# A change to a kernel

A Trainium2 kernel in Tile for eight cores. Each change is traced through the code before it is run; then its result is given, and at the end why.

## The inputs

From the reference program:

~~~python
kernel_name = 'mk_sandwich_d1_jaxref_r4_ddaa05'
_drawn_inputs = setup_float32
def setup_float32(seed: int=0):
    np.random.seed(seed)
    _w = jnp.asarray
    def _L0_attn_setup():
        import jax, jax.numpy as jnp
        import numpy as np
        import math
        D_MODEL = 512
        N_HEADS = 16
        D_HEAD = 128
        BATCH = 2
        SEQ = 512
        key = jax.random.key(0)
        ks = jax.random.split(key, 5)
        std = 0.02
        x = jax.random.normal(ks[0], (BATCH, SEQ, D_MODEL), dtype=jnp.float32)
        W_Q = std * jax.random.normal(ks[1], (N_HEADS, D_HEAD, D_MODEL), dtype=jnp.float32)
        W_K = std * jax.random.normal(ks[2], (N_HEADS, D_HEAD, D_MODEL), dtype=jnp.float32)
        W_V = std * jax.random.normal(ks[3], (N_HEADS, D_HEAD, D_MODEL), dtype=jnp.float32)
        W_O = std * jax.random.normal(ks[4], (N_HEADS, D_MODEL, D_HEAD), dtype=jnp.float32)
        return {'x': x, 'W_Q': W_Q, 'W_K': W_K, 'W_V': W_V, 'W_O': W_O}
    _L0_attn_in = _L0_attn_setup()
    def _L0_ffn_setup():
        import jax, jax.numpy as jnp
        import numpy as np
        D_MODEL = 512
        HIDDEN = int(2 * D_MODEL * 4 / 3)
        def ternary_quant(w):
            s = jnp.mean(jnp.abs(w))
            q = jnp.clip(jnp.round(w / s), -1.0, 1.0) * s
            return w + jax.lax.stop_gradient(q - w)
        key = jax.random.key(0)
        k0, k1, k2, k3 = jax.random.split(key, 4)
        x = jax.random.normal(k0, (4, 1024, D_MODEL), dtype=jnp.float32)
        std_in = 1.0 / np.sqrt(D_MODEL)
        std_h = 1.0 / np.sqrt(HIDDEN)
        w1 = jax.random.uniform(k1, (HIDDEN, D_MODEL), jnp.float32, -std_in, std_in)
        w3 = jax.random.uniform(k2, (HIDDEN, D_MODEL), jnp.float32, -std_in, std_in)
        w2 = jax.random.uniform(k3, (D_MODEL, HIDDEN), jnp.float32, -std_h, std_h)
        return {'x': x, 'w1': w1, 'w3': w3, 'w2': w2}
    _L0_ffn_in = _L0_ffn_setup()
    _d = {'L0_attn_x': _L0_attn_in['x'], 'L0_attn_W_Q': _L0_attn_in['W_Q'], 'L0_attn_W_K': _L0_attn_in['W_K'], 'L0_attn_W_V': _L0_attn_in['W_V'], 'L0_attn_W_O': _L0_attn_in['W_O'], 'L0_ffn_w1': _L0_ffn_in['w1'], 'L0_ffn_w3': _L0_ffn_in['w3'], 'L0_ffn_w2': _L0_ffn_in['w2']}
    _x0 = _d['L0_attn_x']
    _d['L0_attn_x'] = jax.random.normal(jax.random.fold_in(jax.random.key(0), 1), (2, 1024, 512), dtype=_x0.dtype)
    del _x0
    return _d
def setup_float32(seed=0):
    import zlib
    import numpy as np
    out = dict(_drawn_inputs(seed))
    spreads = {}
    factors = {}
    for name, (base, spread) in spreads.items():
        noise = np.random.default_rng([zlib.crc32(name.encode()), seed]).standard_normal(out[name].shape)
        drawn = base * np.exp(spread * noise) if base else spread * noise
        out[name] = jnp.asarray(drawn.astype(out[name].dtype))
    for name, factor in factors.items():
        out[name] = (out[name] * factor).astype(out[name].dtype)
    return out
def setup_inputs():
    return {k: jnp.asarray(v).astype(jnp.bfloat16) for k, v in setup_float32(0).items()}
~~~

## The kernel

This version passes the check below.

~~~python
import functools
import math
import ml_dtypes
import numpy as np
from concourse import bass, mybir
F32 = mybir.dt.float32
BF16 = mybir.dt.bfloat16
ALU = mybir.AluOpType
ACTF = mybir.ActivationFunctionType
AX = mybir.AxisListType
D = 512
S = 1024
HID = 1365
HPC = 4
GROUPS = [list(range(8))]
EPS = 1e-5
NCH = 11
RANGE_LO = 1e-20
RANGE_HI = 1e20
CHUNKS = ((0, 512), (512, 256), (768, 256))
def input_shard_spec():
    heads = (("core_b", "hbm"), None, None)
    return {
        "L0_attn_W_Q": heads,
        "L0_attn_W_K": heads,
        "L0_attn_W_V": heads,
        "L0_attn_W_O": heads,
    }
def kernel(tc, ins, outs):
    nc = tc.nc
    out = outs[0]
    x_rows = ins["L0_attn_x"][:, :, :].flatten_outer_dims()
    wq, wk, wv, wo = (ins["L0_attn_W_" + n] for n in "QKVO")
    w1, w3, w2 = ins["L0_ffn_w1"], ins["L0_ffn_w3"], ins["L0_ffn_w2"]
    scale = 1.0 / math.sqrt(128)
    cst = np.zeros((128, 288), np.float32)
    cst[:, 0:128] = np.eye(128)
    for p in range(128):
        cst[p, 128 + (p // 64) * 16 + p % 16] = 1.0
    cst[:, 160:288] = np.triu(np.ones((128, 128)))
    ctable = nc.inline_tensor(cst.astype(ml_dtypes.bfloat16))
    mtab = np.ones((8, 48), np.float32)
    mtab[7, : 1360 - 1317] = 0.0
    mtable = nc.inline_tensor(mtab)
    with (
        tc.tile_pool(name="const", bufs=1) as cp,
        tc.tile_pool(name="work", bufs=2) as wp,
        tc.tile_pool(name="work3", bufs=3) as wp3,
        tc.tile_pool(name="natp", bufs=3) as npl,
        tc.tile_pool(name="xnp", bufs=4) as xp,
        tc.tile_pool(name="small", bufs=8) as sp,
        tc.tile_pool(name="ps_s", bufs=2, space=bass.MemoryType.PSUM) as ps_s,
        tc.tile_pool(name="ps_f", bufs=1, space=bass.MemoryType.PSUM) as ps_f,
        tc.tile_pool(name="ps_z", bufs=2, space=bass.MemoryType.PSUM) as ps_z,
        tc.tile_pool(name="ps_m", bufs=3, space=bass.MemoryType.PSUM) as ps_m,
    ):
        cc_t = cp.tile([128, 288], BF16, name="cc_t")
        nc.sync.dma_start(out=cc_t[:], in_=ctable[:, :])
        ident = cc_t[:, 0:128]
        sel = cc_t[:, 128:160]
        tri = cc_t[:, 160:288]
        nat = {}
        def load_w(n, w, eng):
            tl = npl.tile([128, HPC, D], BF16, name="nat")
            eng.dma_start(out=tl[:], in_=w[:, :, :].rearrange("h e d -> e h d"))
            nat[n] = tl
        with tc.manual_schedule(engines={mybir.EngineType.SP, mybir.EngineType.Activation}):
            load_w("q", wq, nc.sync)
            pid = nc.partition_id(engines=[mybir.EngineType.SP, mybir.EngineType.Activation])
            base = nc.snap((pid // 4) * 1024)
            xt2 = [cp.tile([128, 2, D], BF16, name=f"x{t2}") for t2 in range(4)]
            def load_x(t2, eng):
                eng.dma_start(out=xt2[t2][:],
                              in_=x_rows[bass.ds(base + t2 * 256, 256), :].rearrange("(t p) d -> p t d", p=128))
            load_x(0, nc.scalar)
            load_x(1, nc.scalar)
            load_w("k", wk, nc.scalar)
            load_x(2, nc.sync)
            load_x(3, nc.sync)
            load_w("v", wv, nc.sync)
            offA = nc.snap(pid * 176)
            offB = nc.s_assert_within(nc.snap(pid * 176 + 128 - (pid // 7) * 43), 0, HID - 48)
            nA = cp.tile([128, 2, D], BF16, name="nA")
            nB = cp.tile([48, 2, D], BF16, name="nB")
            for m, w in ((0, w1), (1, w3)):
                nc.sync.dma_start(out=nA[:, m], in_=w[bass.ds(offA, 128), :])
                nc.sync.dma_start(out=nB[:, m], in_=w[bass.ds(offB, 48), :])
            n2 = cp.tile([128, 4, 176], BF16, name="n2")
            with nc.allow_non_contiguous_dma("w2 column slices"):
                nc.sync.dma_start(out=n2[:, :, 0:128], in_=w2[:, bass.ds(offA, 128)].rearrange("(k p) r -> p k r", p=128))
                nc.sync.dma_start(out=n2[:, :, 128:176], in_=w2[:, bass.ds(offB, 48)].rearrange("(k p) r -> p k r", p=128))
                maskp = cp.tile([48, 1], F32, name="maskp")
                nc.sync.dma_start(out=maskp[:], in_=mtable[bass.ds(pid, 1), :].rearrange("o p -> p o"))
                maskf = cp.tile([128, 48], F32, name="maskf")
                nc.sync.dma_start(out=maskf[:], in_=mtable[bass.ds(pid, 1), :].to_broadcast([128, 48]))
            wonat = npl.tile([128, HPC, D], BF16, name="nat")
            for h in range(HPC):
                nc.sync.dma_start(out=wonat[:, h].rearrange("p (k e) -> p k e", k=4),
                                  in_=wo[h, :, :].rearrange("(k p) e -> p k e", p=128))
            xo = []
            for c, (s0, w) in enumerate(CHUNKS):
                J = w // 128
                t_ = cp.tile([32 * J, D], BF16, name=f"xo{c}")
                for j in range(J):
                    for b in range(2):
                        q = j * 32 + b * 16
                        nc.sync.dma_start(out=t_[q:q + 16, :],
                                          in_=x_rows[bass.ds(pid * 16 + (b * 1024 + s0 + j * 128), 16), :])
                xo.append(t_)
        ones32 = cp.tile([128, 128], F32, name="ones32")
        nc.vector.memset(ones32[:], 1.0)
        mhalf = cp.tile([128, 1], F32, name="mhalf")
        nc.vector.memset(mhalf[:], -0.5)
        eps_t = cp.tile([128, 1], F32, name="eps_t")
        nc.vector.memset(eps_t[:], EPS)
        def copy(i, o, a):
            if i % 2 == 0:
                nc.vector.tensor_copy(out=o, in_=a)
            else:
                nc.scalar.copy(out=o, in_=a)
        def stats(src, n=128):
            st = sp.tile([n, 6], F32, name="st")
            nc.vector.bn_stats(out=st[:], in_=src)
            mv = sp.tile([n, 2], F32, name="mv")
            nc.vector.bn_aggr(out=mv[:], in_=st[:])
            return mv
        def rsqrt(out, var, eps, n):
            p = var.shape[0]
            nc.gpsimd.tensor_scalar(out=out, in0=var, scalar1=eps, scalar2=None, op0=ALU.add)
            nc.gpsimd.tensor_tensor(out=out, in0=out, in1=mhalf[0:p, 0:1].to_broadcast([p, n]), op=ALU.pow)
        def ln_stats(src, eps, n):
            mv = stats(src, n)
            rstd = sp.tile([n, 1], F32, name="rstd")
            rsqrt(rstd[:], mv[:, 1:2], eps, 1)
            return mv, rstd
        def ln_add(dst, src, res, eps, tmp, n, on_act=False):
            mv, rstd = ln_stats(src, eps, n)
            if on_act:
                yield
                nmr = sp.tile([n, 1], F32, name="nmr")
                nc.vector.scalar_tensor_tensor(out=nmr[:], in0=mv[:, 0:1], scalar=-1.0, in1=rstd[:], op0=ALU.mult,
                                               op1=ALU.mult)
                nc.scalar.activation(out=tmp, in_=src, func=ACTF.Identity, scale=rstd[:], bias=nmr[:])
                yield
                nc.vector.tensor_tensor(out=dst, in0=tmp, in1=res, op=ALU.add)
            else:
                nc.vector.tensor_scalar(out=tmp, in0=src, scalar1=mv[:, 0:1], scalar2=None, op0=ALU.subtract)
                yield
                nc.vector.scalar_tensor_tensor(out=dst, in0=tmp, scalar=rstd[:], in1=res, op0=ALU.mult, op1=ALU.add)
        xnT = cp.tile([128, 4, S], BF16, name="xnT")
        wT = {n: cp.tile([128, 4, D], BF16, name=f"w{n}T") for n in "qkv"}
        nc.vector.memset(wT["v"][:, 0, :], 0.0)
        def weight_T(n, who):
            for k in range(4):
                pt = ps_m.tile([128, 4, 128], BF16, name="pm")
                for h in range(HPC):
                    nc.tensor.transpose(pt[:, h], nat[n][:, h, k * 128:(k + 1) * 128], ident)
                copy(who, wT[n][:, k, :], pt[:].rearrange("p h e -> p (h e)"))
        def x_stats(t):
            mv = sp.tile([128, 2], F32, name="mvx")
            st = sp.tile([128, 6], F32, name="st")
            nc.vector.bn_stats(out=st[:], in_=xt2[t // 2][:, t % 2])
            nc.vector.bn_aggr(out=mv[:], in_=st[:])
            rstd = sp.tile([128, 1], F32, name="rstdx")
            rsqrt(rstd[:], mv[:, 1:2], EPS, 1)
            return t, mv, rstd
        def x_norm(t, mv, rstd):
            xn = xp.tile([128, D], BF16, name="xn")
            nc.vector.tensor_scalar(out=xn[:], in0=xt2[t // 2][:, t % 2], scalar1=mv[:, 0:1], scalar2=rstd[:],
                                    op0=ALU.subtract, op1=ALU.mult)
            return t, xn
        def x_T(t, xn):
            pt = ps_m.tile([128, 4, 128], BF16, name="pm")
            for k in range(4):
                nc.tensor.transpose(pt[:, k], xn[:, k * 128:(k + 1) * 128], ident)
            copy(1, xnT[:, :, t * 128:(t + 1) * 128], pt[:])
        def warm(n):
            p = ps_f.tile([128, 512], F32, name="pf")
            for i in range(n):
                nc.tensor.matmul(p[:], lhsT=wT["v"][:, 0, 0:128], rhs=wT["v"][:, 0, :], start=True, stop=True)
        qT = cp.tile([128, HPC, S], BF16, name="qT")
        kT = cp.tile([128, HPC, S], BF16, name="kT")
        v_sb = cp.tile([128, 8, HPC, 129], BF16, name="v_sb")
        nc.gpsimd.memset(v_sb[:, :, :, 128:129], 1.0)
        def project(n, s0, w, h, who):
            dst = qT if n == "q" else kT
            G = 512 // w
            p = ps_m.tile([128, G, w], F32, name="pm")
            for g in range(G):
                for k in range(4):
                    nc.tensor.matmul(p[:, g], lhsT=wT[n][:, k, (h + g) * 128:(h + g + 1) * 128],
                                     rhs=xnT[:, k, s0:s0 + w], start=(k == 0), stop=(k == 3))
            copy(who, dst[:, h:h + G, s0:s0 + w], p[:])
        def project_v(t, who):
            p = ps_m.tile([128, 4, 128], F32, name="pm")
            for k in range(4):
                nc.tensor.matmul(p[:].rearrange("p h e -> p (h e)"), lhsT=xnT[:, k, t * 128:(t + 1) * 128],
                                 rhs=wT["v"][:, k, :], start=(k == 0), stop=(k == 3))
            copy(who, v_sb[:, t, :, 0:128], p[:])
        woT = cp.tile([128, HPC, D], BF16, name="woT")
        def out_weight_T(heads):
            for h in heads:
                pt = ps_m.tile([128, 4, 128], BF16, name="pm")
                for k in range(4):
                    nc.tensor.transpose(pt[:, k], wonat[:, h, k * 128:(k + 1) * 128], ident)
                copy(0, woT[:, h, :], pt[:].rearrange("p k d -> p (k d)"))
        zT = cp.tile([128, HPC, S], BF16, name="zT")
        rl_all = cp.tile([128, 8, HPC], F32, name="rl_all")
        def attend(c):
            s0, w = CHUNKS[c]
            J = w // 128
            mb = s0 // 128
            nm = mb + J
            segs, banks, off = {}, [], 0
            order = list(range(mb)) + [mb + j for j in range(J)]
            if J == 4:
                order = list(range(mb)) + [mb, mb + 1, mb + 3, mb + 2]
            cur, used = [], 0
            for m in order:
                st = max(0, (m - mb) * 128)
                width = w - st
                if used + width > 512:
                    banks.append((cur, off, used))
                    off, cur, used = off + used, [], 0
                cur.append((m, st, used, width))
                segs[m] = (off + used, st)
                used += width
            banks.append((cur, off, used))
            total = off + used
            zn = cp.tile([128, J, HPC, 128], BF16, name=f"zn{J}")
            pTs, zs = {}, {}
            def score(h, b):
                if b == 0:
                    pTs[h] = wp.tile([128, total], BF16, name="pT")
                pT = pTs[h]
                cur, off, used = banks[b]
                sc = ps_s.tile([128, 512], F32, name="sc")
                for m, st, o, width in cur:
                    nc.tensor.matmul(sc[:, o:o + width], lhsT=kT[:, h, m * 128:(m + 1) * 128],
                                     rhs=qT[:, h, s0 + st:s0 + w], start=True, stop=True)
                nc.scalar.activation(out=pT[:, off:off + used], in_=sc[:, 0:used], func=ACTF.Exp, scale=scale)
                for m, st, o, width in cur:
                    if m >= mb:
                        d = pT[:, off + o:off + o + 128]
                        nc.vector.tensor_tensor(out=d, in0=d, in1=tri, op=ALU.mult)
            def mix(h, j):
                pT, jp, jj = pTs[h], j // 2, j % 2
                if jj == 0:
                    zs[h, jp] = ps_z.tile([128, 512], F32, name="z")
                z = zs[h, jp][:, 0:258].rearrange("p (j e) -> p j e", j=2)
                last = mb + j
                for m in range(last + 1):
                    o, st = segs[m]
                    o += j * 128 - st
                    nc.tensor.matmul(z[:, jj], lhsT=pT[:, o:o + 128], rhs=v_sb[:, m, h, :],
                                     start=(m == 0), stop=(m == last))
                if jj == 1:
                    rl = rl_all[:, mb + jp * 2:mb + jp * 2 + 2, h]
                    nc.vector.reciprocal(out=rl, in_=z[:, :, 128])
                    nc.vector.tensor_tensor(out=zn[:, jp * 2:jp * 2 + 2, h], in0=z[:, :, 0:128],
                                            in1=rl.unsqueeze(2).to_broadcast([128, 2, 128]), op=ALU.mult)
            def flip(j):
                pt = ps_m.tile([128, 4, 128], BF16, name="pm")
                for h in range(HPC):
                    nc.tensor.transpose(pt[:, h], zn[:, j, h], ident)
                copy(j, zT[:, :, s0 + j * 128:s0 + (j + 1) * 128], pt[:])
            steps = [functools.partial(score, 0, b) for b in range(len(banks))]
            for h in range(HPC):
                a = [functools.partial(score, h + 1, b) for b in range(len(banks))] if h + 1 < HPC else []
                z_ = [functools.partial(mix, h, j) for j in range(J)]
                while a or z_:
                    if a:
                        steps.append(a.pop(0))
                    if z_ and len(z_) >= len(a):
                        steps.append(z_.pop(0))
            return steps, [functools.partial(flip, j) for j in range(J)]
        cnt = cp.tile([1, 4], F32, name="cnt")
        cnt_all = cp.tile([1, 8, 4], F32, name="cnt_all")
        bad = cp.tile([1, 1], mybir.dt.int32, name="bad")
        def check_range():
            cc = hold["cc"]
            ok = cp.tile([128, 32], F32, name="ok")
            okc = sp.tile([128, 1], F32, name="okc")
            flat = rl_all[:].rearrange("p t h -> p (t h)")
            nc.vector.tensor_scalar(out=ok[:], in0=flat, scalar1=RANGE_LO, scalar2=None, op0=ALU.is_ge)
            nc.vector.scalar_tensor_tensor(out=ok[:], in0=flat, scalar=RANGE_HI, in1=ok[:], op0=ALU.is_le,
                                           op1=ALU.mult, accum_out=okc[:])
            yield
            p = ps_m.tile([1, 1], F32, name="pm")
            nc.tensor.matmul(p[:], lhsT=ones32[:, 0:1], rhs=okc[:], start=True, stop=True)
            yield
            nc.vector.tensor_copy(out=cnt[:], in_=p[:].to_broadcast([1, 4]))
            inc = cc.remote_dma_broadcast_einops(cnt_all[:], cnt[:], remote_sem=cc.sems[8], repeat="R p c -> S p R c")
            cc.wait_inc(cc.sems[8], inc, acquire=[cnt_all[:]], expected_ns=2000)
        def range_flag():
            tot = sp.tile([1, 1], F32, name="okt")
            nc.vector.tensor_reduce(out=tot[:], in_=cnt_all[:, :, 0], axis=AX.X, op=ALU.add)
            nc.vector.tensor_scalar(out=bad[:], in0=tot[:], scalar1=8.0 * 4096 - 0.5, scalar2=None, op0=ALU.is_lt)
            return nc.values_load(bad[0:1, 0:1], min_val=0, max_val=1)
        def attend_max(t):
            L = 128 * (t + 1)
            neg = wp.tile([128, 704], BF16, name="junk")[:, 0:128]
            nc.vector.tensor_tensor(out=neg, in0=ident, in1=tri, op=ALU.subtract)
            nc.vector.tensor_scalar(out=neg, in0=neg, scalar1=1e30, scalar2=None, op0=ALU.mult)
            zn = cp.tile([128, 4, HPC, 128], BF16, name="zn4")[:, 0]
            for h in range(HPC):
                scs = []
                mx = sp.tile([128, 2], F32, name="mx")
                nb = sp.tile([128, 1], F32, name="nb")
                l = sp.tile([128, 2], F32, name="l2")
                nc.vector.memset(l[:], 0.0)
                n = (L + 511) // 512
                for i in range(n):
                    w = min(512, L - i * 512)
                    sc = ps_s.tile([128, 512], F32, name="sc")
                    nc.tensor.matmul(sc[:, 0:w], lhsT=qT[:, h, t * 128:(t + 1) * 128],
                                     rhs=kT[:, h, i * 512:i * 512 + w], start=True, stop=True)
                    if i == n - 1:
                        nc.vector.tensor_tensor(out=sc[:, w - 128:w], in0=sc[:, w - 128:w], in1=neg, op=ALU.add)
                    nc.vector.tensor_reduce(out=mx[:, i:i + 1], in_=sc[:, 0:w], axis=AX.X, op=ALU.max)
                    scs.append((sc, w))
                nc.vector.tensor_reduce(out=nb[:], in_=mx[:, 0:n], axis=AX.X, op=ALU.max)
                nc.vector.tensor_scalar(out=nb[:], in0=nb[:], scalar1=-scale, scalar2=None, op0=ALU.mult)
                P = wp.tile([128, S], BF16, name="pT")
                for i, (sc, w) in enumerate(scs):
                    nc.scalar.activation(out=P[:, i * 512:i * 512 + w], in_=sc[:, 0:w], func=ACTF.Exp, bias=nb[:],
                                         scale=scale, accum_out=l[:, i:i + 1])
                rl = sp.tile([128, 1], F32, name="rlm")
                nc.vector.tensor_reduce(out=rl[:], in_=l[:], axis=AX.X, op=ALU.add)
                nc.vector.reciprocal(out=rl[:], in_=rl[:])
                PT = wp.tile([128, S], BF16, name="pT")
                for m0 in range(0, t + 1, 4):
                    n = min(4, t + 1 - m0)
                    pt = ps_m.tile([128, 4, 128], BF16, name="pm")
                    for m in range(n):
                        nc.tensor.transpose(pt[:, m], P[:, (m0 + m) * 128:(m0 + m + 1) * 128], ident)
                    nc.vector.tensor_copy(out=PT[:, m0 * 128:(m0 + n) * 128], in_=pt[:, 0:n].rearrange("p m q -> p (m q)"))
                z = ps_z.tile([128, 512], F32, name="z")
                for m in range(t + 1):
                    nc.tensor.matmul(z[:, 0:128], lhsT=PT[:, m * 128:(m + 1) * 128], rhs=v_sb[:, m, h, 0:128],
                                     start=(m == 0), stop=(m == t))
                nc.vector.tensor_scalar(out=zn[:, h], in0=z[:, 0:128], scalar1=rl[:], scalar2=None, op0=ALU.mult)
            pt = ps_m.tile([128, 4, 128], BF16, name="pm")
            for h in range(HPC):
                nc.tensor.transpose(pt[:, h], zn[:, h], ident)
            nc.vector.tensor_copy(out=zT[:, :, t * 128:(t + 1) * 128], in_=pt[:])
        sends = {}
        def out_project(c, j):
            s0, w = CHUNKS[c]
            if j == 0:
                sends[c] = npl.tile([128, w // 128, D], BF16, name="nat")
            p = ps_m.tile([128, 512], F32, name="pm")
            for h in range(HPC):
                nc.tensor.matmul(p[:], lhsT=zT[:, h, s0 + j * 128:s0 + (j + 1) * 128], rhs=woT[:, h, :],
                                 start=(h == 0), stop=(h == HPC - 1))
            copy(j, sends[c][:, j], p[:])
        def trade(c):
            recv = recvs[c]
            cc = hold["cc"]
            inc = cc.remote_dma_broadcast_einops(recv[:], sends[c][:], remote_sem=cc.sems[2 + c],
                                                 rearrange="R (S a) j d -> S (R a) j d")
            cc.wait_inc(cc.sems[2 + c], inc, acquire=[recv[:]], expected_ns=2500)
            return recv
        def exchange(c):
            for j in range(CHUNKS[c][1] // 128):
                out_project(c, j)
            return trade(c)
        fw = {}
        def ffn_sums():
            nc.vector.tensor_tensor(out=n2[:, :, 128:176], in0=n2[:, :, 128:176],
                                    in1=maskf[:].unsqueeze(1).to_broadcast([128, 4, 48]), op=ALU.mult)
            asum = cp.tile([128, 4], F32, name="asum")
            asumB = cp.tile([48, 2], F32, name="asumB")
            junk = wp.tile([128, 704], BF16, name="junk")
            for m in range(2):
                nc.scalar.activation(out=junk[0:48, 0:512], in_=nB[:, m], func=ACTF.Abs, scale=maskp[:],
                                     accum_out=asumB[:, m:m + 1])
            nc.vector.tensor_reduce(out=asum[:, 0:2], in_=nA[:], axis=AX.X, op=ALU.add, apply_absolute_value=True)
            nc.scalar.activation(out=junk[:], in_=n2[:].rearrange("p k r -> p (k r)"), func=ACTF.Abs,
                                 accum_out=asum[:, 2:3])
            nc.vector.tensor_tensor(out=asum[0:48, 0:2], in0=asum[0:48, 0:2], in1=asumB[:], op=ALU.add)
            hold["asum"] = asum
        def ffn_total():
            asum = hold["asum"]
            pm = ps_m.tile([1, 3], F32, name="pm")
            nc.tensor.matmul(pm[:], lhsT=ones32[:, 0:1], rhs=asum[:, 0:3], start=True, stop=True)
            tot_mine = cp.tile([1, 4], F32, name="tot_mine")
            nc.gpsimd.memset(tot_mine[:], 0.0)
            nc.vector.tensor_copy(out=tot_mine[:, 0:3], in_=pm[:])
            cc = hold["cc"]
            inc = cc.remote_dma_broadcast_einops(tot_all[:], tot_mine[:], remote_sem=cc.sems[0], repeat="R p c -> S p R c")
            cc.wait_inc(cc.sems[0], inc, acquire=[tot_all[:]], expected_ns=2000)
        def ffn_scales():
            tot = cp.tile([1, 4], F32, name="tot")
            nc.vector.tensor_reduce(out=tot[:], in_=tot_all[:].rearrange("p r c -> p c r"), axis=AX.X, op=ALU.add)
            yield
            pm2 = ps_m.tile([128, 4], F32, name="pm")
            nc.tensor.matmul(pm2[:], lhsT=ones32[0:1, :], rhs=tot[:], start=True, stop=True)
            yield
            s_all = cp.tile([128, 3], F32, name="s_all")
            nc.vector.tensor_scalar(out=s_all[:], in0=pm2[:, 0:3], scalar1=1.0 / (HID * D), scalar2=None, op0=ALU.mult)
            inv_s = cp.tile([128, 3], F32, name="inv_s")
            nc.vector.reciprocal(out=inv_s[:], in_=s_all[:])
            inv_sB = cp.tile([48, 2], F32, name="inv_sB")
            nc.vector.tensor_scalar(out=inv_sB[:], in0=inv_s[0:48, 0:2], scalar1=maskp[:], scalar2=None, op0=ALU.mult)
            def ternarize(ap, sc):
                nc.vector.tensor_scalar(out=ap, in0=ap, scalar1=sc, scalar2=192.0, op0=ALU.mult, op1=ALU.add)
                nc.vector.tensor_scalar(out=ap, in0=ap, scalar1=191.0, scalar2=193.0, op0=ALU.max, op1=ALU.min)
            for m in range(2):
                yield
                ternarize(nA[:, m], inv_s[:, m:m + 1])
                ternarize(nB[:, m], inv_sB[:, m:m + 1])
            yield
            ternarize(n2[:], inv_s[:, 2:3])
            yield
            half_s1 = cp.tile([128, 1], F32, name="half_s1")
            nc.vector.tensor_scalar(out=half_s1[:], in0=s_all[:, 0:1], scalar1=0.5, scalar2=None, op0=ALU.mult)
            epsf = cp.tile([128, 1], F32, name="epsf")
            nc.vector.tensor_tensor(out=epsf[:], in0=inv_s[:, 0:1], in1=inv_s[:, 1:2], op=ALU.mult)
            nc.vector.tensor_tensor(out=epsf[:], in0=epsf[:], in1=inv_s[:, 2:3], op=ALU.mult)
            nc.vector.tensor_tensor(out=epsf[:], in0=epsf[:], in1=epsf[:], op=ALU.mult)
            nc.vector.tensor_scalar(out=epsf[:], in0=epsf[:], scalar1=4.0 * EPS, scalar2=None, op0=ALU.mult)
            fw.update(half_s1=half_s1, epsf=epsf)
        w13m = cp.tile([128, 2 * 4 * 176], BF16, name="w13m")
        w2mA = cp.tile([128, D], BF16, name="w2mA")
        w2mB = cp.tile([48, D], BF16, name="w2mB")
        def unbias(out, in_):
            nc.vector.tensor_scalar(out=out, in0=in_, scalar1=192.0, scalar2=None, op0=ALU.subtract)
        def ffn_flip13(m):
            pt = ps_m.tile([128, 704], BF16, name="pm")
            for k in range(4):
                nc.tensor.transpose(pt[:, k * 128:(k + 1) * 128], nA[:, m, k * 128:(k + 1) * 128], ident)
                nc.tensor.transpose(pt[:, 512 + k * 48:560 + k * 48], nB[:, m, k * 128:(k + 1) * 128], ident[0:48, 0:48])
            unbias(w13m[:, m * 512:(m + 1) * 512], pt[:, 0:512])
            unbias(w13m[:, 1024 + m * 192:1024 + (m + 1) * 192], pt[:, 512:704])
        def ffn_flip2():
            for n, lo, dst in ((128, 0, w2mA), (48, 128, w2mB)):
                pt = ps_m.tile([n, 4, 128], BF16, name="pm")
                for k in range(4):
                    nc.tensor.transpose(pt[:, k], n2[:, k, lo:lo + n], ident)
                unbias(dst[:], pt[:].rearrange("p k d -> p (k d)"))
        def ffn_gather():
            cc = hold["cc"]
            inc = cc.remote_dma_broadcast_einops(w13[:], w13m[:], remote_sem=cc.sems[1], repeat="R p f -> S p R f")
            inc += cc.remote_dma_broadcast_einops(w2a[:], w2mA[:], remote_sem=cc.sems[1],
                                                  repeat="R p d -> S p R d")
            inc += cc.remote_dma_broadcast_einops(w2b[:], w2mB[:], remote_sem=cc.sems[1],
                                                  repeat="R (i j) d -> S (R j) i d", sizes={"i": 3})
            cc.wait_inc(cc.sems[1], inc, acquire=[w13[:], w2a[:], w2b[:]], expected_ns=13000)
        w13B = cp.tile([128, 8, 3, 8, 16], BF16, name="w13B")
        def ffn_repack():
            for i in range(3):
                nc.vector.tensor_copy(
                    out=w13B[:, :, i],
                    in_=w13[:, :, 1024:1408].rearrange("p r (m i j) -> p m i r j", m=8, i=3)[:, :, i],
                )
            def w13_chunk(i, m, k):
                if i < 8:
                    o = m * 512 + k * 128
                    return w13[:, i, o:o + 128]
                return w13B[:, m * 4 + k, i - 8].rearrange("p r j -> p (r j)")
            fw.update(chunk=w13_chunk, w2a=w2a, w2b=w2b)
        kept = {}
        def ffn_pre(c, recv):
            s0, w = CHUNKS[c]
            J = w // 128
            T = 32 * J
            acc = ps_f.tile([T, 512], F32, name="pf")
            for j in range(J):
                nc.tensor.matmul(acc[j * 32:(j + 1) * 32, :], lhsT=sel, rhs=recv[:, j, :], start=True, stop=True)
            x1 = wp3.tile([T, D], F32, name="x1")
            th_t = wp.tile([128, 512], F32, name="th")
            yield from ln_add(x1[:], acc[:], xo[c][:], EPS, th_t[0:T, :], T)
            mv, rstd = ln_stats(x1[:], EPS, T)
            yield
            xn2 = wp.tile([T, D], BF16, name="xn2")
            nc.vector.tensor_scalar(out=xn2[:], in0=x1[:], scalar1=mv[:, 0:1], scalar2=rstd[:],
                                    op0=ALU.subtract, op1=ALU.mult)
            yield
            pt = ps_f.tile([128, 4, T], BF16, name="pf")
            for k in range(4):
                nc.tensor.transpose(pt[:, k], xn2[:, k * 128:(k + 1) * 128], ident[0:T, 0:T])
            xn2T = wp.tile([128, 4, T], BF16, name="xn2T")
            nc.scalar.copy(out=xn2T[:], in_=pt[:])
            kept[c] = (x1, xn2T)
        def ffn_h(c, g, grp):
            xn2T = kept[c][1]
            T = CHUNKS[c][1] // 4
            G = 512 // T
            i0 = grp * G
            n = min(G, NCH - i0)
            h1 = ps_s.tile([128, G, T], F32, name="sc")
            h3 = ps_m.tile([128, G, T], F32, name="pm")
            for m, hp in ((1, h3), (0, h1)):
                for i in range(n):
                    for k in range(4):
                        nc.tensor.matmul(hp[:, i], lhsT=fw["chunk"](i0 + i, m, k),
                                         rhs=xn2T[:, k, :], start=(k == 0), stop=(k == 3))
            th_t = wp.tile([128, 512], F32, name="th")
            th = th_t[:].rearrange("p (g t) -> p g t", t=T)[:, 0:n]
            pr_t = wp.tile([128, 512], F32, name="pr")
            pr = pr_t[:].rearrange("p (g t) -> p g t", t=T)[:, 0:n]
            nc.scalar.copy(out=pr, in_=h3[:, 0:n])
            nc.scalar.activation(out=th, in_=h1[:, 0:n], func=ACTF.Tanh, scale=fw["half_s1"][:])
            yield
            nc.vector.tensor_tensor(out=pr, in0=h1[:, 0:n], in1=pr, op=ALU.mult)
            nc.vector.scalar_tensor_tensor(out=g[:, i0:i0 + n], in0=th, scalar=1.0, in1=pr, op0=ALU.add, op1=ALU.mult)
        def ffn_y(c, g):
            T = CHUNKS[c][1] // 4
            y = ps_z.tile([T, 512], F32, name="z")
            for i in range(NCH):
                rhs = fw["w2a"][:, i, :] if i < 8 else fw["w2b"][:, i - 8, :]
                nc.tensor.matmul(y[:], lhsT=g[:, i], rhs=rhs, start=(i == 0), stop=(i == NCH - 1))
            return y
        def ffn_post(c, y, on_act=False):
            x1 = kept[c][0]
            s0, w = CHUNKS[c]
            J = w // 128
            T = 32 * J
            th_t = wp.tile([128, 512], F32, name="th")
            fin = wp.tile([T, D], BF16, name="fin")
            yield from ln_add(fin[:], y[:], x1[:], fw["epsf"][0:T, :], th_t[0:T, :], T, on_act)
            every = everys[c]
            cc = hold["cc"]
            inc = cc.remote_dma_broadcast_einops(every, fin[:], remote_sem=cc.sems[5 + c], repeat="R p f -> S p R f")
            cc.wait_inc(cc.sems[5 + c], inc, acquire=[every], expected_ns=3500)
            for j in range(J):
                for b in range(2):
                    o = s0 + j * 128
                    q = j * 32 + b * 16
                    eng = nc.sync if (j + b) % 2 == 0 or c < 2 else nc.scalar
                    eng.dma_start(out=out[b, o:o + 128, :].rearrange("(r a) d -> a r d", r=8),
                                  in_=every[q:q + 16, :, :])
        hold = {}
        def program():
            ET = mybir.EngineType
            ALL4 = {ET.PE, ET.DVE, ET.Activation, ET.Pool}
            with tc.manual_schedule(engines=ALL4):
                warm(8)
                weight_T("q", 1)
                warm(8)
                t0 = x_stats(0)
                t1 = x_stats(1)
                x_T(*x_norm(*t0))
                t2 = x_stats(2)
                x_T(*x_norm(*t1))
                weight_T("k", 1)
                project("q", 0, 256, 0, 1)
                t3 = x_stats(3)
                n2_ = x_norm(*t2)
                project("q", 0, 256, 2, 1)
                x_T(*n2_)
                project("k", 0, 256, 0, 1)
                t4 = x_stats(4)
                n3 = x_norm(*t3)
                project("k", 0, 256, 2, 1)
                x_T(*n3)
                t5 = x_stats(5)
                n4 = x_norm(*t4)
                project("q", 256, 256, 0, 1)
                project("q", 256, 256, 2, 1)
                x_T(*n4)
                t6 = x_stats(6)
                n5 = x_norm(*t5)
                t7 = x_stats(7)
                n6 = x_norm(*t6)
                n7 = x_norm(*t7)
                project("k", 256, 256, 0, 0)
                x_T(*n5)
                project("k", 256, 256, 2, 0)
                weight_T("v", 0)
                x_T(*n6)
                x_T(*n7)
                ffn_sums()
                for t in range(4):
                    project_v(t, t)
                ffn_total()
                P_ = functools.partial
                y, gens = {}, {}
                g = [wp3.tile([128, NCH, CHUNKS[c][1] // 4], BF16, name="g") for c in range(3)]
                def go(key, make=None, *a):
                    if make is not None:
                        gens[key] = make(*a)
                    next(gens[key], None)
                def pre(c, first=False):
                    go(("pre", c), *((ffn_pre, c, recvs[c]) if first else ()))
                def h_(c, grp, first=False):
                    go(("h", c, grp), *((ffn_h, c, g[c], grp) if first else ()))
                def mix_y(c):
                    y[c] = ffn_y(c, g[c])
                def post(c, first=False):
                    go(("post", c), *((ffn_post, c, y[c], c < 2) if first else ()))
                def run(steps, at):
                    for i, st in enumerate(steps):
                        st()
                        for f in at.get(i, ()):
                            f()
                proj = [P_(project, n, 512, 512, h, 1) for h in range(HPC) for i, n in enumerate("qk")]
                sc_ = P_(go, "scale")
                steps, flips = attend(0)
                run(steps, {1: [proj[0]], 4: [proj[1]], 7: [proj[2]], 10: [proj[3]], 12: [P_(go, "scale", ffn_scales)],
                            13: [proj[4]], 14: [sc_], 15: [sc_], 16: [sc_, proj[5]], 17: [sc_], 18: [sc_], 19: [sc_],
                            21: [proj[6]], 23: [P_(ffn_flip13, 0)], 25: [proj[7]], 26: [P_(ffn_flip13, 1)]})
                V = [P_(project_v, t, 1) for t in range(8)]
                V[4]()
                ffn_flip2()
                ffn_gather()
                V[5]()
                flips[0]()
                steps, flips1 = attend(1)
                out0 = [P_(out_project, 0, j) for j in range(4)]
                run(steps, {0: [flips[1]], 1: [V[6]], 3: [V[7]], 4: [P_(out_weight_T, range(2))],
                            6: [flips[2]], 7: [P_(out_weight_T, range(2, 4))], 8: [flips[3]], 9: [out0[0]],
                            11: [out0[1]], 13: [out0[2]], 17: [out0[3]], 18: [P_(trade, 0)]})
                steps, flips2 = attend(2)
                run(steps, {1: [flips1[0]], 2: [flips1[1]], 4: [P_(out_project, 1, 0)], 5: [ffn_repack],
                            6: [P_(out_project, 1, 1), P_(trade, 1)],
                            10: [P_(pre, 0, True)], 12: [P_(pre, 0)], 14: [P_(pre, 0)],
                            20: [P_(pre, 0), P_(pre, 1, True)], 22: [P_(h_, 0, 0, True)]})
                h_(0, 0)
                flips2[0]()
                h_(0, 1, True)
                flips2[1]()
                h_(0, 1)
                pre(1)
                out_project(2, 0)
                out_project(2, 1)
                trade(2)
                pre(1)
                h_(0, 2, True)
                pre(1)
                h_(0, 2)
                pre(2, True)
                mix_y(0)
                pre(2)
                h_(1, 0, True)
                h_(1, 1, True)
                pre(2)
                h_(1, 0)
                h_(1, 1)
                post(0, True)
                pre(2)
                h_(2, 0, True)
                post(0)
                post(0)
                h_(2, 1, True)
                h_(2, 0)
                mix_y(1)
                h_(2, 1)
                go("check", check_range)
                post(1, True)
                mix_y(2)
                go("check")
                go("check")
                post(1)
                post(1)
                post(2, True)
                post(2)
        def redo():
            for t in range(8):
                attend_max(t)
            for c in range(3):
                for _ in ffn_pre(c, exchange(c)):
                    pass
                g = wp3.tile([128, NCH, CHUNKS[c][1] // 4], BF16, name="g")
                for grp in range(3 if c == 0 else 2):
                    for _ in ffn_h(c, g, grp):
                        pass
                for _ in ffn_post(c, ffn_y(c, g)):
                    pass
        recvs = [cp.tile([128, w // 128, D], BF16, name=f"recv{c}") for c, (s0, w) in enumerate(CHUNKS)]
        every0 = cp.tile([128, 8, D], BF16, name="every0")
        every1 = cp.tile([128, 8, D], BF16, name="every1")
        everys = [every0[:], every1[0:64], every1[64:128]]
        tot_all = cp.tile([1, 8, 4], F32, name="tot_all")
        w13 = cp.tile([128, 8, 1408], BF16, name="w13")
        w2a = cp.tile([128, 8, D], BF16, name="w2a")
        w2b = cp.tile([128, 3, D], BF16, name="w2b")
        shared = [t[:] for t in recvs + [every0, every1, tot_all, cnt_all, w13, w2a, w2b]]
        with tc.collective(replica_groups=GROUPS, shared_outs=shared, sems=9) as cc:
            hold["cc"] = cc
            program()
        with tc.If(range_flag() > 0):
            shared = [t[:] for t in recvs + [every0, every1]]
            with tc.collective(replica_groups=GROUPS, shared_outs=shared, sems=9) as cc:
                hold["cc"] = cc
                redo()
~~~

## The check

Each version is built for the chip and then run in the instruction-level simulator with its race detector on. The run must end, and the outputs must be finite and agree with the reference within bounds. A version can fail by a data race, a semaphore race, a deadlock, NaN or inf, wrong values, a read of memory that it has not written, or a refusal by the build. The simulator fills memory that was never written with NaN and refuses most reads of bytes that still belong to an earlier tile. Tile gives a tile its slot at its first write; tiles of one tag take their slots in the order in which the code first writes them, while other ready work may be reordered; a deadlock over slots is found when the kernel is built.

## Change 1, to the kernel above

~~~diff
--- before.py
+++ after.py
@@ -144,6 +144,7 @@
                 yield
                 nc.vector.tensor_tensor(out=dst, in0=tmp, in1=res, op=ALU.add)
             else:
+                yield
                 nc.vector.tensor_scalar(out=tmp, in0=src, scalar1=mv[:, 0:1], scalar2=None, op0=ALU.subtract)
                 yield
                 nc.vector.scalar_tensor_tensor(out=dst, in0=tmp, scalar=rstd[:], in1=res, op0=ALU.mult, op1=ALU.add)
@@ -409,6 +410,7 @@
             for m in range(2):
                 yield
                 ternarize(nA[:, m], inv_s[:, m:m + 1])
+                yield
                 ternarize(nB[:, m], inv_sB[:, m:m + 1])
             yield
             ternarize(n2[:], inv_s[:, 2:3])
@@ -450,6 +452,7 @@
         w13B = cp.tile([128, 8, 3, 8, 16], BF16, name="w13B")
         def ffn_repack():
             for i in range(3):
+                yield
                 nc.vector.tensor_copy(
                     out=w13B[:, :, i],
                     in_=w13[:, :, 1024:1408].rearrange("p r (m i j) -> p m i r j", m=8, i=3)[:, :, i],
@@ -471,13 +474,14 @@
             x1 = wp3.tile([T, D], F32, name="x1")
             th_t = wp.tile([128, 512], F32, name="th")
             yield from ln_add(x1[:], acc[:], xo[c][:], EPS, th_t[0:T, :], T)
+            yield
             mv, rstd = ln_stats(x1[:], EPS, T)
             yield
             xn2 = wp.tile([T, D], BF16, name="xn2")
             nc.vector.tensor_scalar(out=xn2[:], in0=x1[:], scalar1=mv[:, 0:1], scalar2=rstd[:],
                                     op0=ALU.subtract, op1=ALU.mult)
             yield
-            pt = ps_f.tile([128, 4, T], BF16, name="pf")
+            pt = ps_m.tile([128, 4, T], BF16, name="pm")
             for k in range(4):
                 nc.tensor.transpose(pt[:, k], xn2[:, k * 128:(k + 1) * 128], ident[0:T, 0:T])
             xn2T = wp.tile([128, 4, T], BF16, name="xn2T")
@@ -582,8 +586,11 @@
                     if make is not None:
                         gens[key] = make(*a)
                     next(gens[key], None)
-                def pre(c, first=False):
-                    go(("pre", c), *((ffn_pre, c, recvs[c]) if first else ()))
+                def pre(c, n=1):
+                    if ("pre", c) not in gens:
+                        gens["pre", c] = ffn_pre(c, recvs[c])
+                    for _ in range(n):
+                        go(("pre", c))
                 def h_(c, grp, first=False):
                     go(("h", c, grp), *((ffn_h, c, g[c], grp) if first else ()))
                 def mix_y(c):
@@ -598,47 +605,51 @@
                 proj = [P_(project, n, 512, 512, h, 1) for h in range(HPC) for i, n in enumerate("qk")]
                 sc_ = P_(go, "scale")
                 steps, flips = attend(0)
-                run(steps, {1: [proj[0]], 4: [proj[1]], 7: [proj[2]], 10: [proj[3]], 12: [P_(go, "scale", ffn_scales)],
-                            13: [proj[4]], 14: [sc_], 15: [sc_], 16: [sc_, proj[5]], 17: [sc_], 18: [sc_], 19: [sc_],
-                            21: [proj[6]], 23: [P_(ffn_flip13, 0)], 25: [proj[7]], 26: [P_(ffn_flip13, 1)]})
+                run(steps, {1: [proj[0]], 4: [proj[1]], 7: [proj[2]], 10: [proj[3]], 11: [P_(go, "scale", ffn_scales)],
+                            13: [proj[4], sc_], 14: [sc_], 16: [proj[5], sc_], 17: [sc_], 18: [sc_], 19: [proj[6], sc_],
+                            21: [sc_], 22: [P_(ffn_flip13, 0)], 24: [proj[7], P_(ffn_flip13, 1)]})
                 V = [P_(project_v, t, 1) for t in range(8)]
                 V[4]()
                 ffn_flip2()
                 ffn_gather()
                 V[5]()
                 flips[0]()
+                rep = P_(go, "rep")
                 steps, flips1 = attend(1)
                 out0 = [P_(out_project, 0, j) for j in range(4)]
-                run(steps, {0: [flips[1]], 1: [V[6]], 3: [V[7]], 4: [P_(out_weight_T, range(2))],
+                run(steps, {0: [flips[1]], 1: [V[6]], 2: [sc_], 3: [V[7]], 4: [P_(out_weight_T, range(2))],
                             6: [flips[2]], 7: [P_(out_weight_T, range(2, 4))], 8: [flips[3]], 9: [out0[0]],
                             11: [out0[1]], 13: [out0[2]], 17: [out0[3]], 18: [P_(trade, 0)]})
                 steps, flips2 = attend(2)
-                run(steps, {1: [flips1[0]], 2: [flips1[1]], 4: [P_(out_project, 1, 0)], 5: [ffn_repack],
-                            6: [P_(out_project, 1, 1), P_(trade, 1)],
-                            10: [P_(pre, 0, True)], 12: [P_(pre, 0)], 14: [P_(pre, 0)],
-                            20: [P_(pre, 0), P_(pre, 1, True)], 22: [P_(h_, 0, 0, True)]})
+                pre0, pre1, pre2 = (P_(pre, c) for c in range(3))
+                run(steps, {1: [flips1[0]], 2: [flips1[1]], 4: [P_(out_project, 1, 0)],
+                            5: [P_(out_project, 1, 1)], 6: [P_(trade, 1)], 7: [pre0], 9: [pre0], 11: [pre0], 13: [pre0],
+                            15: [P_(go, "rep", ffn_repack), rep], 17: [pre0], 18: [rep], 20: [rep], 22: [pre0],
+                            21: [pre1]})
+                h_(0, 0, True)
+                pre(1)
                 h_(0, 0)
                 flips2[0]()
-                h_(0, 1, True)
                 flips2[1]()
-                h_(0, 1)
-                pre(1)
                 out_project(2, 0)
                 out_project(2, 1)
                 trade(2)
-                pre(1)
+                pre(1, 2)
+                h_(0, 1, True)
+                h_(0, 1)
                 h_(0, 2, True)
                 pre(1)
                 h_(0, 2)
-                pre(2, True)
+                pre(1)
+                h_(1, 0, True)
+                pre(2, 2)
                 mix_y(0)
-                pre(2)
-                h_(1, 0, True)
+                h_(1, 0)
                 h_(1, 1, True)
-                pre(2)
-                h_(1, 0)
+                pre(2, 2)
                 h_(1, 1)
                 post(0, True)
+                pre(2)
                 pre(2)
                 h_(2, 0, True)
                 post(0)
@@ -655,6 +666,7 @@
                 post(1)
                 post(1)
                 post(2, True)
+                post(2)
                 post(2)
         def redo():
             for t in range(8):
~~~

### Trace

1. The hunks in order.
 - `ln_add`, non-ACT branch: one more `yield` between `ln_stats` and the subtraction. Touches `acc`/`y` and `th`.
 - `ffn_scales`: one more `yield` between `ternarize(nA...)` and `ternarize(nB...)`, in both trips.
 - `ffn_repack`: becomes a generator that yields before each copy into `w13B`.
 - `ffn_pre`: one more `yield` before the second `ln_stats`; `pt` moves from tag `pf` (1 slot) to `pm` (3 slots).
 - `pre`: creates its generator on first use and takes a count.
 - Schedule: `sc_`, the flips, `pre0`, `rep`, `h_` and `pre` calls are moved.
 - Tail: one more `post(2)`.

2. Is `ffn_scales` driven to its end? Its pieces are now tot; pm2; s_all, inv_s, inv_sB; A0; B0; A1; B1; n2; half_s1 with epsf and `fw.update`. That is 8 yields, so 9 calls. `attend(0)` has widths 512, 384, 128, 256, hence 3 banks. Its steps are 3 + 3×7 + 4 = 28, indices 0 to 27, so every key is reached. Calls fall at 11, 13, 14, 16, 17, 18, 19, 21: eight. The ninth is `2: [sc_]` in `attend(1)`, which has 3 + 3×5 + 2 = 20 steps. Complete.

3. Do the flips read ternarized weights? A0 is call 4 (step 16), B0 call 5 (17), A1 call 6 (18), B1 call 7 (19), n2 call 8 (21). `ffn_flip13(0)` is at 22, `ffn_flip13(1)` at 24, and `ffn_flip2()` follows the run. Every writer is traced before its reader. `half_s1` is set long before the first `h_`, and `epsf` before `post`.

4. Is the pm2 slot held too long? It is written at 13 after `proj[4]` and read at 14 by `nc.vector.tensor_scalar(out=s_all[:]...)`. No `pm` tile is allocated between, so three slots suffice. `tot_all` is read at 11 instead of 12, and `cc.wait_inc(cc.sems[0], inc, acquire=[tot_all[:]]...)` was already issued by `ffn_total()`.

5. Does `ffn_repack` finish before `fw["chunk"]` is used? A generator that is merely called would do nothing. Call 1 stops at the first yield with no copy, call 2 copies i=0, call 3 copies i=1, and call 4 copies i=2 and runs `fw.update`. `attend(2)` has widths 256×7 and 128, so 4 banks, and 4 + 3×6 + 2 = 24 steps. Key 15 holds two calls, 18 one, 20 one: four. All three slices and the dictionary entries exist before `h_(0, 0, True)`, which now follows the run. The `w13` reads come after `ffn_gather`, whose wait acquires it.

6. Is `ffn_pre` driven to its end for each chunk? Pieces: acc matmuls with stats; subtract; x1 add; second stats; xn2; transposes, copy and `kept[c]`. Five yields, six calls.
 - Chunk 0: steps 7, 9, 11, 13, 17, 22, six; `kept[0]` precedes `h_(0, 0, True)`.
 - Chunk 1: step 21, then 1, 2, 1, 1 calls: six, the last just before `h_(1, 0, True)`.
 - Chunk 2: 2, 2, 1, 1: six, the last just before `h_(2, 0, True)`.
 `trade(0)` is at step 18 of `attend(1)`; `trade(1)` at 6, before 21; `trade(2)` before `pre(2, 2)`. So each `recv` is read after its wait is traced.

7. Could `acc` deadlock on the single `pf` slot? Its last reader is now piece 2, since `tensor_scalar(out=tmp, in0=src...)` moved past a yield. acc0 lives from step 7 to 9. acc1 lives from 21 to the first `pre(1)` after the run. acc2 is both written and read inside `pre(2, 2)`. Never two at once. `pt` in `pm` is at most 128×4 bf16, 1 KiB, one bank; it is read by `nc.scalar.copy` in the same piece. The pool sizes still make 2+1+2+3 = 8 banks.

8. Could the `th` tag (2 slots) be asked for a third live tile? All four compute engines keep program order here, so count live tiles.
 - h(0,0) holds one, `pre(1)` piece 2 a second; `h_(0, 0)` releases the first and `pre(1, 2)` the second.
 - h(0,1) opens and closes; h(0,2) opens, `pre(1)` piece 5 writes no `th`, `h_(0, 2)` closes.
 - h(1,0) one, `pre(2, 2)` piece 2 a second; `h_(1, 0)` releases its own, h(1,1) takes that slot: two live. `pre(2, 2)` piece 3 releases one, `h_(1, 1)` the other.
 - h(2,0) one, the second `post(0)` call writes one, the third reads it, h(2,1) takes it: two.
 - The `tile()` call in `post(0, True)` takes no slot, as the ACT branch writes `tmp` only in its second piece.
 Never three. This was the tightest place.

9. Other tags. `pr` and `sc` have at most two live, at h(2,0) with h(2,1). `xn2T` has two slots: xn2T1 is written after h(0,2) has issued its matmuls, and xn2T2 after h(1,1). `z`: y0 is read out by the second `post(0)`, y1 follows it, y2 is the second live tile. `mv` and `rstd` have 8 slots with few live. `x1` has three slots for three chunks.

10. Does `post(2)` end? It takes the non-ACT branch, with two yields, so three calls: `post(2, True)`, `post(2)`, `post(2)`. The broadcast and stores run in the third. Posts 0 and 1 take the ACT branch, still two yields and three calls. The calls to `check` are unchanged at three.

11. Order elsewhere: `flips2[0]` and `flips2[1]` precede `out_project(2, ...)`; `out_project(1,1)` at 5 follows `flips1` at 1 and 2 and precedes `trade(1)`. `redo` exhausts its generators with `for` loops, so added yields change nothing there. Nothing new touches the remote semaphores: the trades keep their order on every core and indices 2 to 4.

12. Operand rules: no arithmetic changed. The transposes into `pt` keep a bf16 output with whole, even rows, and the Trainium skill says a transpose of 2-byte elements lands right when each run is aligned and even.

13. Weighing: every lengthened generator receives exactly its new number of calls, and no reader overtakes its writer. The riskiest new access is `pre(2, 2)` writing `th` while h(1,0), and then h(1,1), holds the other slot; it is closed by `h_(1, 0)` before `h_(1, 1, True)`. The forecast is a pass.

Verdict before the run: it passes the check (chance of passing: 91 in 100).

### Result

The version passed the check.

## Why change 1 passed

A near version deadlocked:

~~~text
concourse.bass_interp.DeadlockException: Deadlock detected!
Tile pf_1262 (needed by I-1263, InstMatmult from kernel.py::486) is waiting for a slot of tag 'pf' (without tag= or offset=, a tile's tag is its name) of pool 'ps_f' (bufs=1); all of that tag's slots are held by pf_1242.
If the tiles on a line above must be live at the same time, raise bufs= for their tag or give some of them another tag.
Core 0, ins I-1264, InstMatmult from kernel.py::486 deadlocked waiting for instruction I-1263, InstMatmult from kernel.py::486 to start in instruction I-1264
[cut]
~~~

From that version to this one:

~~~diff
--- before.py
+++ after.py
@@ -482,5 +482,5 @@
                                     op0=ALU.subtract, op1=ALU.mult)
             yield
-            pt = ps_f.tile([128, 4, T], BF16, name="pf")
+            pt = ps_m.tile([128, 4, T], BF16, name="pm")
             for k in range(4):
                 nc.tensor.transpose(pt[:, k], xn2[:, k * 128:(k + 1) * 128], ident[0:T, 0:T])
~~~

The place most easily broken is the one slot of tag `pf`: `tc.tile_pool(name="ps_f", bufs=1, ...)`. Step 21 of `attend(2)` calls `pre1`, whose matmuls fill chunk 1's `acc`. The extra `yield` in `ln_add` leaves its last reader, `nc.vector.tensor_scalar(out=tmp, in0=src, ...)`, to the `pre(1)` after the run. In between, step 22 calls `pre0` for the sixth time, which transposes into chunk 0's `pt`.

`pt = ps_m.tile([128, 4, T], BF16, name="pm")` keeps that transpose off the held slot.

The near version names `pt` `pf`. Its message has pf_1262, needed by the InstMatmult of the transpose line, waiting while pf_1242 holds the only slot; the message does not say which tile pf_1242 is, but the code does: chunk 1's `acc` is the only `pf` tile first written between chunk 0's `acc`, last read at step 9, and this transpose.

The cycle, from the code: under `manual_schedule` TensorE and VectorE keep the written order. Step 23, `mix(3, 1)`, puts its matmuls behind the blocked transposes. Its reciprocal stands on VectorE ahead of the subtraction that would free `acc`. So the transpose waits for the subtraction, which waits for matmuls behind the transpose. The message gives the slot rule; the code gives the order. With `pm`, `nc.scalar.copy(out=xn2T[:], in_=pt[:])` reads the tile in the same piece.

The trace in hindsight. The forecast was right. Step 7 decided it: the `acc` tiles never overlap on `pf`, and `pt` is a `pm` tile read in its own piece. It did not say that `pt` at step 22 falls inside chunk 1's `acc` life, from step 21 to the first `pre(1)` after the run; the code shows that, and the near version's message shows the clash on the slot. The recounts hold: 28, 20 and 24 steps, nine calls of `ffn_scales`, four of `ffn_repack`, six of each `ffn_pre`, two live `th` tiles. The result settles the doubts over slots, `th` included, in the build and the simulator; a run on a chip is not run.

To carry over. When a yield is added between a PSUM tile's write and its last read in interleaved generators, list every tile of that tag first written in the widened gap, and check whether the freeing read stands behind work that waits for that tile.
